# A change to a kernel

A Trainium2 kernel in Tile for eight cores. Each change is traced through the code before it is run; then its result is given, and at the end why.

## The inputs

From the reference program:

~~~python
kernel_name = 'mk_adj_preln_d2_adj_r2_c40eba'
_drawn_inputs = setup_float32
def setup_float32(seed: int=0):
    np.random.seed(seed)
    _w = jnp.asarray
    def _rec_inputs():
        import jax
        import jax.numpy as jnp
        _gk = jax.random.key(0)
        x = -0.0002037 + 1 * jax.random.normal(jax.random.fold_in(_gk, 1), (5000, 128), jnp.float32)
        _a = jax.random.bernoulli(jax.random.fold_in(_gk, 2), 0.0032, (5000, 5000))
        _af = _a.astype(jnp.float32)
        adj = _af
        return (x, adj)
    x, adj = _rec_inputs()
    def _L0_gnn_setup():
        import jax, jax.numpy as jnp
        import numpy as np
        N = 5000
        F = 128
        C = 16
        AL = 0.1
        EPS = 1e-12
        key = jax.random.key(0)
        k1, k2, k3, k4 = jax.random.split(key, 4)
        A = (jax.random.uniform(k1, (N, N)) > 0.99).astype(jnp.float32)
        x = jax.random.normal(k2, (N, F), dtype=jnp.float32)
        h0 = jax.random.normal(k3, (N, F), dtype=jnp.float32)
        labels = jax.random.randint(k4, (N,), 0, C)
        y = jax.nn.one_hot(labels, C, dtype=jnp.float32)
        return {'input': x, 'A': A, 'h0': h0, 'y': y}
    _L0_gnn_all = _L0_gnn_setup()
    _L0_gnn_in = {k: v for k, v in _L0_gnn_all.items() if k in ('h0', 'y')}
    del _L0_gnn_all
    def _L1_gnn_setup():
        import jax, jax.numpy as jnp
        import numpy as np
        N = 4096
        D = 128
        ALPHA = 0.2
        NEG_INF = -9000000000000000.0
        key = jax.random.key(0)
        k1, k2, k3, k4, k5, k6 = jax.random.split(key, 6)
        inputs = jax.random.normal(k1, (N, D), dtype=jnp.float32)
        adj = (jax.random.uniform(k2, (N, N)) < 32.0 / N).astype(jnp.float32)
        adj = jnp.maximum(adj, jnp.eye(N, dtype=jnp.float32))
        cmt_weight = jax.random.uniform(k3, (N, 1), dtype=jnp.float32)
        W = jax.random.normal(k4, (D, D), dtype=jnp.float32) * (1.0 / np.sqrt(D))
        a1 = jax.random.normal(k5, (D, 1), dtype=jnp.float32) * 0.1
        a2 = jax.random.normal(k6, (D, 1), dtype=jnp.float32) * 0.1
        return {'inputs': inputs, 'adj': adj, 'cmt_weight': cmt_weight, 'W': W, 'a1': a1, 'a2': a2}
    _L1_gnn_all = _L1_gnn_setup()
    _L1_gnn_in = {k: v for k, v in _L1_gnn_all.items() if k in ('cmt_weight', 'W', 'a1', 'a2')}
    del _L1_gnn_all
    return {'x': x, 'adj': adj, 'L0_gnn_h0': _L0_gnn_in['h0'], 'L0_gnn_y': _L0_gnn_in['y'], 'L1_gnn_cmt_weight': _L1_gnn_in['cmt_weight'], 'L1_gnn_W': _L1_gnn_in['W'], 'L1_gnn_a1': _L1_gnn_in['a1'], 'L1_gnn_a2': _L1_gnn_in['a2']}
def setup_float32(seed=0):
    import zlib
    import numpy as np
    out = dict(_drawn_inputs(seed))
    spreads = {}
    factors = {'L1_gnn_a1': 3.676}
    for name, (base, spread) in spreads.items():
        noise = np.random.default_rng([zlib.crc32(name.encode()), seed]).standard_normal(out[name].shape)
        drawn = base * np.exp(spread * noise) if base else spread * noise
        out[name] = jnp.asarray(drawn.astype(out[name].dtype))
    for name, factor in factors.items():
        out[name] = (out[name] * factor).astype(out[name].dtype)
    return out
def setup_inputs():
    return {k: jnp.asarray(v).astype(jnp.bfloat16) for k, v in setup_float32(0).items()}
~~~

## The kernel

This version passes the check below.

~~~python
import math
from contextlib import ExitStack
import concourse.bass as bass
from concourse import mybir
from concourse.libnrt import PhysicalAddress
from concourse.masks import make_identity
from concourse.replica_groups import get_dma_mask_from_physical, logical_to_physical_core_id
AF = mybir.ActivationFunctionType
ALU = mybir.AluOpType
AX = mybir.AxisListType
BF = mybir.dt.bfloat16
F32 = mybir.dt.float32
U16 = mybir.dt.uint16
ET = mybir.EngineType
N, D, C = 5000, 128, 16
NT, NB, P = 40, 5, 128
NR = 8
OWN = NB * P
LAST = N - OWN
JL = NT - NB
DUP = NT * P - N
PW = 136
HW_ = PW // 2
F0 = 40.0
RMAX = math.exp(0.8 * F0)
FSAFE = 39.0
EPS = 1e-5
TINY = 1e-30
RW = 64
E1 = 3
def input_shard_spec():
    return {}
def kernel(tc, ins, outs):
    nc = tc.nc
    V, S, G, T = nc.vector, nc.scalar, nc.gpsimd, nc.tensor
    x, adj, h0, y = ins["x"], ins["adj"], ins["L0_gnn_h0"], ins["L0_gnn_y"]
    W, a1, a2 = ins["L1_gnn_W"], ins["L1_gnn_a1"], ins["L1_gnn_a2"]
    out = outs[0]
    pid = nc.partition_id()
    base = nc.s_assert_within(pid * OWN - (pid // 7) * DUP, 0, LAST,
                              skip_runtime_bounds_check_because="4480 - 120 is the largest value, at pid 7")
    def rows(t):
        return t[bass.ds(base, OWN), :].rearrange("(b p) f -> p b f", p=P)
    with (
        tc.sbuf_pool(name="cst", bufs=1) as cst,
        tc.sbuf_pool(name="big", bufs=1) as big,
        tc.sbuf_pool(name="sml", bufs=2) as sml,
        tc.tile_pool(name="drm", bufs=1, space=bass.MemoryType.DRAM) as drm,
        ExitStack() as late,
        ExitStack() as early,
    ):
        xs = big.tile([P, NB, D], BF, name="xs")
        hown = cst.tile([P, NB, D], BF, name="hown")
        at = big.tile([P, NB, NT, P], BF, name="at")
        ph1 = early.enter_context(tc.sbuf_pool(name="ph1", bufs=1))
        h = ph1.tile([P, NT, D], BF, name="h")
        yt = cst.tile([P, NT, 32], BF, name="yt")
        wn = cst.tile([P, D], BF, name="wn")
        av = cst.tile([P, 2], BF, name="av")
        h0s = cst.tile([P, NB, D], BF, name="h0s")
        V.memset(yt[:], 0.0)
        mk = big.tile([P, NT, NB, P], BF, name="mk")
        an = mk[:].rearrange("p t b i -> p (t b i)")[:, NT * OWN - N:NT * OWN]
        with tc.manual_schedule(engines={ET.SP}):
            nc.sync.dma_start(out=xs[:], in_=rows(x))
            nc.sync.dma_start(out=yt[:, 0:JL, 0:C], in_=y[0:LAST + DUP, :].rearrange("(t p) c -> p t c", p=P))
            nc.sync.dma_start(out=yt[:, JL:NT, 0:C], in_=y[LAST:N, :].rearrange("(t p) c -> p t c", p=P))
            for lo, hi in ((0, 2048), (2048, N)):
                nc.sync.dma_start(out=an[:, lo:hi], in_=adj[bass.ds(base, P), lo:hi])
        G.dma_start(out=wn[:], in_=W[:, :])
        G.dma_start(out=av[:, 0:1], in_=a2[:, :])
        G.dma_start(out=av[:, 1:2], in_=a1[:, :])
        S.preload_act_table_set("natural_log_exp_and_others")
        def load_at(b):
            for lo, hi, c in ((0, JL, 0), (JL, NT, LAST)):
                nc.sync.dma_start_transpose(out=at[:, b, lo:hi, :], in_=adj[bass.ds(base + b * P, P), c:c + (hi - lo) * P])
        ident = cst.tile([P, P], BF, name="ident")
        tn = cst.tile([P, P], BF, name="tn")
        V.memset(tn[:], TINY * N / P)
        wide = cst.tile([P, 4 * P], BF, name="wide")
        V.memset(wide[:], 1.0)
        onesb = wide[:, 0:P]
        epst = cst.tile([P, 1], F32, name="epst")
        V.memset(epst[:], EPS)
        lnc = cst.tile([P, 2], F32, name="lnc")
        V.memset(lnc[:, 0:1], math.log(0.8))
        V.memset(lnc[:, 1:2], math.log(0.2))
        negone = cst.tile([P, 1], F32, name="negone")
        V.memset(negone[:], -1.0)
        val = cst.tile([P, NT], BF, name="val")
        V.memset(val[:], 1.0)
        V.memset(val[0:DUP, JL:JL + 1], 0.0)
        vdup = cst.tile([P, RW], BF, name="vdup")
        V.memset(vdup[:], 1.0)
        V.memset(vdup[0:DUP, :], 0.0)
        vown = cst.tile([P, NB], F32, name="vown")
        V.tensor_copy(out=vown[:], in_=val[:, bass.ds(pid * NB, NB)])
        y4 = cst.tile([P, 10, P], BF, name="y4")
        own4 = cst.tile([P, NB, P], BF, name="own4")
        wcat = cst.tile([P, D + 2], BF, name="wcat")
        xh = cst.tile([P, NB, D], F32, name="xh")
        x1 = cst.tile([P, NB, D], F32, name="x1")
        x1p = cst.tile([P, NB, D], F32, name="x1p")
        x1d = drm.tile([NB * P, D], F32, name="x1d")
        payf = [cst.tile([P, n, HW_], F32, name=f"payf{k}") for k, n in enumerate((E1, NB - E1))]
        every = [big.tile([P, NR, n, HW_], F32, name=f"every{k}") for k, n in enumerate((E1, NB - E1))]
        for t in payf:
            V.memset(t[:], 0.0)
        rrow = cst.tile([P, NB, P], BF, name="rrow")
        safe = cst.tile([1, 1], mybir.dt.int32, name="safe")
        free = at[:].rearrange("p b t i -> p (b t i)")
        gath = [free[:, 0:3072].rearrange("p (r b f) -> p r b f", r=NR, f=D),
                free[:, 3072:5120].rearrange("p (r b f) -> p r b f", r=NR, f=D)]
        gv = free[:, 5120:11520].rearrange("p (k n) -> p k n", n=NB * P)
        xwv = free[:, 11520:19200].rearrange("p (k n) -> p k n", n=NB * P)
        rlv = free[:, 19200:25600].rearrange("p (k n) -> p k n", n=NB * P)
        with tc.psum_pool(name="psA", bufs=1) as psA, tc.psum_pool(name="psS", bufs=1) as psS:
            def y_prep():
                for q0, q1 in ((0, 8), (8, 10)):
                    tp = psA.tile([P, 8, P], BF, name="acc", bufs=3)
                    for q in range(q0, q1):
                        T.transpose(tp[:, q - q0, :], yt[:, 4 * q:4 * q + 4, :].rearrange("p a c -> p (a c)"), ident[:])
                    S.activation(out=y4[:, q0:q1, :], in_=tp[:, 0:q1 - q0, :], func=AF.Copy)
                yown = cst.tile([P, NB, 4, 32], BF, name="yown")
                V.tensor_copy(out=yown[:], in_=yt[:, bass.ds(pid * NB, NB), None, :].to_broadcast([P, NB, 4, 32]))
                tp = psA.tile([P, 8, P], BF, name="acc", bufs=3)
                for b in range(NB):
                    T.transpose(tp[:, b, :], yown[:, b, :, :].rearrange("p a c -> p (a c)"), ident[:])
                S.activation(out=own4[:], in_=tp[:, 0:NB, :], func=AF.Copy)
            def w_prep():
                tp = psA.tile([P, 8, P], BF, name="acc", bufs=3)
                T.transpose(tp[:, 0, :], wn[:], ident[:])
                wt = cst.tile([P, P], BF, name="wt")
                V.tensor_copy(out=wt[:], in_=tp[:, 0, :])
                tpf = psA.tile([P, 2], F32, name="acc", bufs=3)
                T.matmul(tpf[:], lhsT=wt[:], rhs=av[:], start=True, stop=True)
                V.tensor_copy(out=wcat[:, 0:D], in_=wn[:])
                V.tensor_copy(out=wcat[:, D:D + 2], in_=tpf[:])
                T.matmul(tpf[0:1, 0:1], lhsT=wcat[:, D:D + 1], rhs=wcat[:, D:D + 1], start=True, stop=True)
                V.tensor_scalar(out=safe[:], in0=tpf[0:1, 0:1], scalar1=FSAFE * FSAFE / D, scalar2=None, op0=ALU.is_le)
            def a_prep(q):
                tp = psA.tile([P, 8, P], BF, name="acc", bufs=3)
                for k in range(8):
                    j = 8 * q + k
                    c = j * P if j < JL else LAST + (j - JL) * P
                    T.transpose(tp[:, k, :], an[:, c:c + P], ident[:])
                V.tensor_copy(out=at[:, 0, 8 * q:8 * q + 8, :], in_=tp[:])
            def warm(n):
                wm = psA.tile([P, 512], F32, name="acc", bufs=3)
                for _ in range(n):
                    T.matmul(wm[:, 0:P], lhsT=ident[:], rhs=onesb, start=True, stop=True)
            def ln_own():
                st = sml.tile([P, NB, 6], F32, name="st")
                for t in range(NB):
                    V.bn_stats(out=st[:, t, :], in_=xs[:, t, :])
                mv = sml.tile([P, 4, NB], F32, name="mv")
                s, d, m2, _ = (mv[:, k, :] for k in range(4))
                V.tensor_tensor(out=d, in0=st[:, :, 1], in1=st[:, :, 4], op=ALU.subtract)
                V.tensor_tensor(out=m2, in0=st[:, :, 2], in1=st[:, :, 5], op=ALU.add)
                V.tensor_tensor(out=s, in0=st[:, :, 1], in1=st[:, :, 4], op=ALU.add)
                V.tensor_tensor(out=d, in0=d, in1=d, op=ALU.mult)
                V.scalar_tensor_tensor(out=m2, in0=d, scalar=32.0, in1=m2, op0=ALU.mult, op1=ALU.add)
                rs = sml.tile([P, NB], F32, name="rs")
                S.activation(out=rs[:], in_=m2, func=AF.Ln, scale=1.0 / D, bias=epst[:])
                S.activation(out=rs[:], in_=rs[:], func=AF.Exp, scale=-0.5)
                V.tensor_tensor(out=rs[:], in0=rs[:], in1=vown[:], op=ALU.mult)
                nmr = sml.tile([P, NB], F32, name="nmr")
                V.scalar_tensor_tensor(out=nmr[:], in0=s, scalar=-0.5, in1=rs[:], op0=ALU.mult, op1=ALU.mult)
                for t in range(NB):
                    if t < 3:
                        V.tensor_scalar(out=hown[:, t, :], in0=xs[:, t, :], scalar1=rs[:, t:t + 1],
                                        scalar2=nmr[:, t:t + 1], op0=ALU.mult, op1=ALU.add)
                    else:
                        S.activation(out=hown[:, t, :], in_=xs[:, t, :], func=AF.Relu,
                                     scale=rs[:, t:t + 1], bias=nmr[:, t:t + 1])
                V.tensor_scalar(out=hown[:, 0:3, :], in0=hown[:, 0:3, :], scalar1=0.0, scalar2=None, op0=ALU.max)
            LAG = 3
            WARM = 5
            FILL = (8, 8, 8, 4)
            THIRDS = ((0, 3, 6), (3, 6, 18), (6, 10, 32))
            tiles = {}
            rsums = psA.tile([P, 8, RW], F32, name="rsums")
            def scores(b, t, mid=lambda: None):
                q0, q1, _ = THIRDS[t]
                ss = ph1.tile([P, 16, P], BF, name="ss", bufs=LAG + 3)
                ab = ph1.tile([P, 16, P], BF, name="ab", bufs=LAG + 1)
                tiles[b, t] = ss, ab
                sp = [psS.tile([P, 2, 4, P], F32, name=f"sp{k}") for k in range(2)]
                def half(k):
                    for q in range(q0, q1):
                        for g in range(2):
                            o = 64 * k + 32 * g
                            T.matmul(sp[k][:, g, q - q0, :], lhsT=y4[o:o + 32, q, :], rhs=own4[o:o + 32, b, :],
                                     start=True, stop=True, tile_position=(o, 0))
                    S.activation(out=ss[:, 0:4 * (q1 - q0), :].rearrange("p (q g) i -> p g q i", g=4)[:, 2 * k:2 * k + 2, :, :],
                                 in_=sp[k][:, :, 0:q1 - q0, :], func=AF.Copy)
                half(0)
                mid()
                half(1)
            def share(b, t):
                q0, q1, p0 = THIRDS[t]
                return q0, q1, p0 + 4 * (b == NB - 1 and t == 2)
            def mult(b, t):
                q0, q1, p0 = share(b, t)
                ss, ab = tiles[b, t]
                n, k = 4 * (q1 - q0), p0 - 4 * q0
                G.tensor_tensor(out=ss[:, k:n, :], in0=ss[:, k:n, :], in1=at[:, b, p0:4 * q1, :], op=ALU.mult)
                V.tensor_tensor(out=ss[:, 0:k, :], in0=ss[:, 0:k, :], in1=at[:, b, 4 * q0:p0, :], op=ALU.mult)
            def absol(b, t):
                q0, q1, _ = THIRDS[t]
                ss, ab = tiles[b, t]
                n = 4 * (q1 - q0)
                V.tensor_scalar(out=ab[:, 0:n, :].bitcast(U16), in0=ss[:, 0:n, :].bitcast(U16),
                                scalar1=0x7FFF, scalar2=None, op0=ALU.bitwise_and)
            def prod(b, t):
                q0, q1, _ = THIRDS[t]
                ss, ab = tiles[b, t]
                if t == 0:
                    tiles[b] = psA.tile([P, 512], F32, name="acc", bufs=3)
                for j in range(4 * q0, 4 * q1):
                    T.matmul(tiles[b][:, 0:D], lhsT=ss[:, j - 4 * q0, :], rhs=h[:, j, :], start=(j == 0), stop=(j == NT - 1))
            def rowsum(b, t):
                q0, q1, _ = THIRDS[t]
                ss, ab = tiles[b, t]
                for j in range(4 * q0, 4 * q1):
                    T.matmul(rsums[:, b, :], lhsT=ab[:, j - 4 * q0, :], rhs=vdup[:] if j == JL else onesb[:, 0:RW], start=(j == 0), stop=(j == NT - 1))
            def chain(b):
                cb, rsum = tiles[b], rsums[:, b, :]
                acc = cb[:, 0:D]
                wp = cb[:, D:2 * D + 2]
                usum = cb[:, 2 * D + 2:2 * D + 3]
                ztp = cb[:, 264:264 + P // 2].bitcast(BF)
                ri = sml.tile([P, 1], F32, name="ri", bufs=3)
                st = sml.tile([P, 6], F32, name="st2", bufs=3)
                mv = sml.tile([P, 2], F32, name="mv2", bufs=3)
                rs = sml.tile([P, 1], F32, name="rs2", bufs=3)
                rs8 = sml.tile([P, 2], F32, name="rs8", bufs=3)
                ln = sml.tile([P, 1], F32, name="ln", bufs=3)
                rsb = sml.tile([P, 1], BF, name="rsb", bufs=3)
                z = sml.tile([P, D], BF, name="z", bufs=3)
                zt = sml.tile([P, P], BF, name="zt", bufs=3)
                r = sml.tile([P, 1], F32, name="r", bufs=3)
                dd = sml.tile([P, 1], F32, name="dd", bufs=3)
                dg = sml.tile([P, P], BF, name="dg", bufs=NB)
                pk, bb = (0, b) if b < E1 else (1, b - E1)
                pay = payf[pk][:].bitcast(BF)
                pf = payf[pk][:, bb, D // 2 + 1:D // 2 + 4]
                def s0():
                    V.tensor_scalar(out=ri[:], in0=rsum[:, 0:1], scalar1=1e-12, scalar2=1.0 / 0.9, op0=ALU.max, op1=ALU.mult)
                def s1():
                    V.reciprocal(out=ri[:], in_=ri[:])
                def s2():
                    V.scalar_tensor_tensor(out=x1[:, b, :], in0=acc, scalar=ri[:], in1=xh[:, b, :],
                                           op0=ALU.mult, op1=ALU.add)
                    nc.sync.dma_start(out=x1d[b * P:(b + 1) * P, :], in_=x1[:, b, :])
                def s3():
                    V.bn_stats(out=st[:], in_=x1[:, b, :])
                def s4():
                    V.bn_aggr(out=mv[:], in_=st[:])
                def s4a():
                    S.activation(out=ln[:], in_=mv[:, 1:2], func=AF.Ln, bias=epst[:])
                    S.activation(out=rs[:], in_=ln[:], func=AF.Exp, scale=-0.5)
                    S.activation(out=rs8[:, 0:1], in_=ln[:], func=AF.Exp, scale=-0.5, bias=lnc[:, 0:1])
                    S.activation(out=rs8[:, 1:2], in_=ln[:], func=AF.Exp, scale=-0.5, bias=lnc[:, 1:2])
                    if b > 0:
                        S.activation(out=rsb[:], in_=ln[:], func=AF.Exp, scale=-0.5)
                def s5():
                    V.tensor_scalar(out=z[:], in0=x1[:, b, :], scalar1=mv[:, 0:1], scalar2=0.0, op0=ALU.subtract, op1=ALU.max)
                def s5a():
                    if b == 0:
                        V.tensor_tensor(out=rsb[:], in0=rs[:], in1=vown[:, b:b + 1], op=ALU.mult)
                        V.tensor_tensor(out=rs[:], in0=rs[:], in1=vown[:, b:b + 1], op=ALU.mult)
                def s6():
                    T.transpose(ztp, z[:], ident[:])
                def s6a():
                    V.tensor_copy(out=zt[:], in_=ztp)
                def s7():
                    T.matmul(wp, lhsT=zt[:], rhs=wcat[:], start=True, stop=True)
                    T.matmul(usum, lhsT=z[:], rhs=rsb[:], start=True, stop=True)
                def s7r():
                    S.activation(out=r[:], in_=wp[:, D + 1:D + 2], func=AF.Exp, scale=rs8[:, 0:1])
                def s7b():
                    S.activation(out=dd[:], in_=wp[:, D:D + 1], func=AF.Exp, scale=rs8[:, 1:2])
                    S.activation(out=pf[:, 1:2], in_=wp[:, D:D + 1], func=AF.Exp, scale=rs8[:, 0:1])
                    S.activation(out=pf[:, 0:1], in_=wp[:, D:D + 1], func=AF.Copy, scale=rs[:])
                    S.activation(out=pf[:, 2:3], in_=usum, func=AF.Copy)
                    if b > 0:
                        S.activation(out=pay[:, bb, D:D + 1], in_=dd[:], func=AF.Copy)
                def s7a():
                    V.tensor_scalar(out=pay[:, bb, 0:D], in0=wp[:, 0:D], scalar1=rs[:], scalar2=dd[:], op0=ALU.mult, op1=ALU.mult)
                    if b == 0:
                        V.tensor_scalar(out=pay[:, bb, D:D + 1], in0=dd[:], scalar1=vown[:, b:b + 1], scalar2=None, op0=ALU.mult)
                def s8():
                    V.tensor_scalar(out=r[:], in0=r[:], scalar1=RMAX, scalar2=None, op0=ALU.min)
                    V.tensor_scalar(out=dg[:], in0=ident[:], scalar1=r[:], scalar2=None, op0=ALU.mult)
                dgs.append(dg)
                return dict(s0=s0, s1=s1, s2=s2, s3=s3, s4=s4, s4a=s4a, s5=s5, s5a=s5a, s6=s6, s6a=s6a, s7=s7, s7a=s7a,
                            s7r=s7r, s7b=s7b, s8=s8)
            dgs = []
            WHEN = {(1, "v"): ["s0"], (1, "a"): ["s1"], (1, "b"): ["s2"], (1, "c"): ["s3"], (2, "v"): ["s4"], (2, "a"): ["s5"],
                    (3, "m"): ["s4a"], (3, "v"): ["s5a"], (4, "m"): ["s6"], (4, "v"): ["s6a"], (5, "m"): ["s7", "s7r", "s7b"],
                    (5, "v"): ["s8", "s7a"]}
            def run(b, *names):
                for n in names:
                    if n in steps[b]:
                        steps[b].pop(n)()
            def rows_of_r(b0, b1):
                if b0 == 0:
                    tiles["rp"] = psS.tile([P, 2, 4, P], F32, name="sp1")
                rp = tiles["rp"][:].rearrange("p g q i -> p (g q) i")
                for b in range(b0, b1):
                    T.matmul(rp[:, b, :], lhsT=onesb, rhs=dgs[b][:], start=True, stop=True)
                S.activation(out=rrow[:, b0:b1, :], in_=rp[:, b0:b1, :], func=AF.Copy)
            steps = {}
            live = {}
            def slot(i, name):
                for b, i0 in live.items():
                    if (i - i0, name) in WHEN:
                        run(b, *WHEN[i - i0, name])
            def mask(b, t):
                lo, hi = 4 * THIRDS[t][0], 4 * THIRDS[t][1]
                V.tensor_scalar(out=mk[:, lo:hi, b, :], in0=at[:, b, lo:hi, :], scalar1=0.0, scalar2=None, op0=ALU.is_gt)
            def gprep(b, eng):
                eng.tensor_tensor(out=gv[:, 0:NR, b * P:(b + 1) * P], in0=mk[:, 4::NB, b, :],
                                  in1=rrow[:, b, None, :].to_broadcast([P, NR, P]), op=ALU.mult)
                eng.tensor_tensor(out=gv[:, NR:NR + 2, b * P:(b + 1) * P], in0=mk[:, 3 * NB + 2::4 * NB, b, :],
                                  in1=rrow[:, b, None, :].to_broadcast([P, 2, P]), op=ALU.mult)
            with tc.manual_schedule(engines={ET.PE, ET.Activation, ET.DVE, ET.Pool, ET.SP}):
                make_identity(nc, ident[:])
                ln_own()
                y_prep()
                w_prep()
                a_prep(0)
                a_prep(1)
                with tc.collective(replica_groups=[list(range(8))], shared_outs=[h[:]], sems=1) as ch:
                    ch.remote_dma_broadcast_einops(h[:].rearrange("p (r b) f -> p r b f", r=NR), hown[:],
                                                   remote_sem=ch.sems[0], repeat="R p b f -> S p R b f")
                    ch.wait_inc(ch.sems[0], 16, acquire=[h[:]])
                load_at(1)
                nc.sync.dma_start(out=h0s[:], in_=rows(h0))
                for b in range(2, NB):
                    load_at(b)
                order = [(b, t) for b in range(NB) for t in range(3)]
                def send(k):
                    cc.remote_dma_broadcast_einops(every[k][:], payf[k][:], remote_sem=cc.sems[k], repeat="R p b f -> S p R b f")
                last = len(order)
                made = summed = 0
                for i in range(last + 1):
                    lag = LAG if i < 10 else 2 if i < last else 1
                    done = []
                    while made < min(i - lag + 1, last):
                        done.append(order[made])
                        made += 1
                    def mid():
                        slot(i, "m")
                        for d in done:
                            prod(*d)
                    if i < last:
                        scores(*order[i], mid=mid)
                        if i < 2:
                            for q in ((2,), (3, 4))[i]:
                                a_prep(q)
                        if i < 4:
                            warm(FILL[i])
                        while summed < i - (2 if i < 12 else 1):
                            rowsum(*order[summed])
                            summed += 1
                    else:
                        mid()
                    if i == 3:
                        V.scalar_tensor_tensor(out=xh[:], in0=h0s[:], scalar=0.1, in1=xs[:], op0=ALU.mult, op1=ALU.add)
                    slot(i, "p")
                    slot(i, "v")
                    slot(i, "e")
                    if 1 <= i < last + 1:
                        absol(*order[i - 1])
                    if i == last:
                        while summed < last:
                            rowsum(*order[summed])
                            summed += 1
                    slot(i, "a")
                    if i < last:
                        mult(*order[i])
                    slot(i, "b")
                    if 1 <= i < last + 1 and order[i - 1][0] < 4:
                        mask(*order[i - 1])
                    slot(i, "c")
                    for b, t in done:
                        if t == 2:
                            live[b], steps[b] = i, chain(b)
                    slot(i, "q")
                    if i == last - 2:
                        cc = late.enter_context(tc.collective(
                            replica_groups=[list(range(8))], shared_outs=[t[:] for t in every] + gath, sems=4))
                run(2, "s6", "s6a", "s7", "s7r", "s7b", "s8", "s7a")
                send(0)
                run(3, "s4", "s5", "s4a", "s6")
                run(4, "s0", "s1", "s2", "s3")
                run(3, "s6a")
                rows_of_r(0, 3)
                warm(8)
                gprep(0, G)
                run(4, "s4", "s5", "s4a")
                run(3, "s7", "s7r", "s7b")
                warm(4)
                mask(4, 0)
                run(4, "s6", "s6a")
                run(3, "s8", "s7a")
                warm(4)
                run(4, "s7", "s7r", "s7b")
                rows_of_r(3, 4)
                warm(8)
                run(4, "s8")
                rows_of_r(4, 5)
                run(4, "s7a")
                send(1)
                gprep(1, G)
                gprep(2, G)
                warm(14)
            nc.sync.dma_start(out=x1p[:], in_=x1d[:].rearrange("(p b) f -> p b f", b=NB))
        with tc.psum_pool(name="ps2", bufs=1, reuse_waits="tile") as ps2:
            for k in range(2):
                cc.wait_inc(cc.sems[k], 16, acquire=[every[k][:]])
            accs = [ps2.tile([P, 512], F32, name=f"accs{b}") for b in range(NB)]
            started = set()
            rr = rrow[:].rearrange("p b i -> p (b i)")
            ut = cst.tile([P, 2], F32, name="ut")
            utb = cst.tile([P, P], BF, name="utb")
            def gather_rows(w, k, r, t, bs=range(NB), stop=False):
                for b in bs:
                    T.matmul(accs[b][:, 0:D + 1], lhsT=w[:, b::NB], rhs=every[k][:].bitcast(BF)[:, r, t, 0:D + 1],
                             start=(b not in started), stop=stop)
                    started.add(b)
            def weights(w, k, r, t):
                V.tensor_scalar(out=w, in0=rr, scalar1=every[k][:, r, t, D // 2 + 2:D // 2 + 3], scalar2=1.0,
                                op0=ALU.mult, op1=ALU.max)
            def edges(k, r, t):
                return mk[:, r * NB + k * E1 + t, :, :].rearrange("p b i -> p (b i)")
            def share_out():
                own, pool, act = [], [], []
                for k, n in enumerate((E1, NB - E1)):
                    for r in range(NR):
                        for t in range(n):
                            if k * E1 + t == 4 or (k * E1 + t == 2 and r in (3, 7)):
                                act.append((k, r, t))
                            elif k * E1 + t == 1 or (k and r in (1, 4, 6)):
                                pool.append((k, r, t))
                            else:
                                own.append((k, r, t))
                ev = []
                td, tp, ta = 0, 5000, 6000
                for m, x in enumerate(act):
                    ev.append((2600 + 1500 * m if not x[0] else 3900 + 350 * m, "pem", x))
                    ta = max(ta, 4500 * x[0]) + 813
                    ev.append((ta - 813, "act", x))
                    ev.append((ta + 200, "pe", x))
                n, wait = 0, None
                def mask_last(td):
                    if wait is None:
                        return td
                    ev.append((td, "tt", wait))
                    ev.append((td + 402 + 150, "pe", wait))
                    return td + 402
                while own or pool:
                    n += 1
                    if pool and (not own or tp < td + 1500):
                        x, mine = pool.pop(0), False
                    else:
                        x, mine = own.pop(0), True
                    ev.append((td, "ts", x))
                    td = mask_last(td + 296)
                    wait = x if mine else None
                    if not mine:
                        tp = max(tp, td + 150)
                        ev.append((tp, "pool", x))
                        tp += 1349
                        ev.append((tp + 150, "pe", x))
                    if n in (1, 3, 4, 5):
                        ev.append((td, {1: "m1", 3: "m2", 4: "g3", 5: "g4"}[n], None))
                        td += 800 if n > 3 else 500
                    if n == 22:
                        ev.append((td, "u", None))
                        td += 500
                mask_last(td)
                ev.sort(key=lambda z: z[0])
                return ev
            with tc.manual_schedule(engines={ET.PE, ET.Activation, ET.DVE, ET.Pool}):
                ev = share_out()
                left = sum(e[1] == "pe" for e in ev)
                held, ends = {}, []
                nx = nr = 0
                done = set()
                for _, what, x in ev:
                    if x is None:
                        assert what != "g4" or "m2" in done
                        done.add(what)
                    if what == "ts":
                        held[x] = xwv[:, nx % 12, :]
                        nx += 1
                        weights(held[x], *x)
                    elif what in ("tt", "pool"):
                        jt = x[1] * NB + x[0] * E1 + x[2]
                        assert (jt < 12 or "m1" in done) and (jt < 24 or "m2" in done)
                        (V if what == "tt" else G).tensor_tensor(out=held[x], in0=held[x], in1=edges(*x), op=ALU.mult)
                    elif what == "act":
                        assert done >= {"g3", "g4"}
                        k, r, t = x
                        held[x] = rlv[:, nr, :]
                        nr += 1
                        S.activation(out=held[x], in_=gv[:, r if k else NR + r // 4, :], func=AF.Relu,
                                     scale=every[k][:, r, t, D // 2 + 2:D // 2 + 3], bias=negone[:])
                    elif what == "pem":
                        assert done >= {"m1", "m2"}
                        gather_rows(edges(*x), *x)
                    elif what in ("g3", "g4"):
                        gprep(int(what[1]), V)
                    elif what in ("m1", "m2"):
                        mask(4, int(what[1]))
                    elif what == "u":
                        for k in range(2):
                            V.tensor_reduce(out=ut[:, k:k + 1], in_=every[k][:, :, :, D // 2 + 3], axis=AX.XY, op=ALU.add)
                        V.tensor_tensor(out=ut[:, 0:1], in0=ut[:, 0:1], in1=ut[:, 1:2], op=ALU.add)
                        V.tensor_scalar(out=utb[:], in0=onesb, scalar1=ut[:, 0:1], scalar2=TINY, op0=ALU.mult, op1=ALU.mult)
                    else:
                        left -= 1
                        if left == 8:
                            for b in range(NB):
                                T.matmul(accs[b][:, 0:D], lhsT=utb[:], rhs=wn[:], start=False, stop=False)
                                T.matmul(accs[b][:, D:D + 1], lhsT=tn[:], rhs=onesb[:, 0:1], start=False, stop=False)
                        if left < 5:
                            ends.append((held[x], x))
                        else:
                            gather_rows(held[x], *x)
                for bs in (range(0, 3), range(3, NB)):
                    for w, x in ends:
                        gather_rows(w, *x, bs=bs, stop=w is ends[-1][0])
            rd = cst.tile([P, NB], F32, name="rd")
            with tc.manual_schedule(engines={ET.Activation, ET.DVE}):
                for k, (b0, b1) in enumerate(((0, 3), (3, 5))):
                    nu = [sml.tile([P, D], F32, name="nu", bufs=3) for _ in range(b0, b1)]
                    for b in range(b0, b1):
                        V.reciprocal(out=rd[:, b:b + 1], in_=accs[b][:, D:D + 1])
                    for b in range(b0, b1):
                        S.activation(out=nu[b - b0][:], in_=accs[b][:, 0:D], func=AF.Relu, scale=rd[:, b:b + 1])
                    for b in range(b0, b1):
                        V.tensor_tensor(out=gath[k][:, 0, b - b0, :], in0=nu[b - b0][:], in1=x1p[:, b, :], op=ALU.add)
            for arm in tc.SwitchCoreId([ET.Pool], n=128):
                rank = arm.logical % NR
                first = arm.logical - rank
                home = logical_to_physical_core_id(first, arm.node_id_4)
                for k in range(2):
                    if rank:
                        pa = PhysicalAddress.from_phys(home, node_id=arm.node_id_4)
                        cc.remote_dma(gath[k][:, rank, :, :], gath[k][:, 0, :, :], remote_sem=cc.sems[2 + k], pid=pa.pnc,
                                      routing_id=pa.rid, dma_engine_mask=get_dma_mask_from_physical(arm.pa.phys, home))
                    else:
                        come = sum(get_dma_mask_from_physical(logical_to_physical_core_id(first + r, arm.node_id_4), home).bit_count()
                                   for r in range(1, NR))
                        cc.wait_inc(cc.sems[2 + k], come, acquire=[gath[k]])
            for k, (b0, b1) in enumerate(((0, 3), (3, 5))):
                nb = b1 - b0
                eng = (nc.sync, nc.scalar)[k]
                eng.dma_start(out=out[0:7 * 640, :].rearrange("(r p b) f -> p r b f", r=7, b=NB)[:, :, b0:b1, :],
                              in_=gath[k][:, 0:7, :, :])
                eng.dma_start(out=out[LAST + DUP:N, :].rearrange("(p b) f -> p b f", b=NB)[:, b0:b1, :],
                              in_=gath[k][DUP // NB:P, 7, :, :])
        late.close()
        early.close()
        ok = nc.values_load(safe[0:1, 0:1], min_val=0, max_val=1)
        with tc.If(ok == 0):
            guarded(tc, nc, base, adj, out, x1, wcat, ident, epst, free, mk[:].rearrange("p t b i -> p (t b i)"))
def guarded(tc, nc, base, adj, out, x1, wcat, ident, epst, m1, m2):
    V, S, G, T = nc.vector, nc.scalar, nc.gpsimd, nc.tensor
    with (
        tc.sbuf_pool(name="gs", bufs=1) as gs,
        tc.sbuf_pool(name="gt", bufs=2) as gt,
        tc.psum_pool(name="gp", bufs=1) as gp,
    ):
        own = gs.tile([P, NB, HW_], F32, name="own")
        alls = gs.tile([P, NR, NB, HW_], F32, name="alls")
        res = gs.tile([P, NB, D], BF, name="res")
        allr = m1[:, 20160:25280].rearrange("p (r b f) -> p r b f", r=NR, f=D)
        f1 = gs.tile([P, NB], F32, name="f1")
        idf = gs.tile([P, P], F32, name="idf")
        V.tensor_copy(out=idf[:], in_=ident[:])
        onesf = gs.tile([P, P], F32, name="onesf")
        V.memset(onesf[:], 1.0)
        V.memset(own[:], 0.0)
        for b in range(NB):
            st = gt.tile([P, 6], F32, name="gst")
            V.bn_stats(out=st[:], in_=x1[:, b, :])
            mv = gt.tile([P, 2], F32, name="gmv")
            V.bn_aggr(out=mv[:], in_=st[:])
            rs = gt.tile([P, 1], F32, name="grs")
            S.activation(out=rs[:], in_=mv[:, 1:2], func=AF.Ln, bias=epst[:])
            S.activation(out=rs[:], in_=rs[:], func=AF.Exp, scale=-0.5)
            z = gt.tile([P, D], F32, name="gz")
            V.tensor_scalar(out=z[:], in0=x1[:, b, :], scalar1=mv[:, 0:1], scalar2=rs[:], op0=ALU.subtract, op1=ALU.mult)
            zb = gt.tile([P, D], BF, name="gzb")
            V.tensor_scalar(out=zb[:], in0=z[:], scalar1=0.0, scalar2=None, op0=ALU.max)
            tp = gp.tile([P, P], BF, name="gtp")
            T.transpose(tp[:], zb[:], ident[:])
            zt = gt.tile([P, P], BF, name="gzt")
            V.tensor_copy(out=zt[:], in_=tp[:])
            wp = gp.tile([P, D + 2], F32, name="gwp")
            T.matmul(wp[:], lhsT=zt[:], rhs=wcat[:], start=True, stop=True)
            V.tensor_copy(out=own[:].bitcast(BF)[:, b, 0:D], in_=wp[:, 0:D])
            V.tensor_copy(out=own[:, b, D // 2 + 1:D // 2 + 2], in_=wp[:, D:D + 1])
            V.tensor_copy(out=f1[:, b:b + 1], in_=wp[:, D + 1:D + 2])
        inc = nc.gpsimd.remote_dma_broadcast_local_sem_inc
        with tc.collective(replica_groups=[list(range(8))], shared_outs=[alls[:], allr], sems=4) as c:
            c.remote_dma_broadcast_einops(alls[:], own[:], remote_sem=c.sems[0], local_sem=c.sems[1],
                                          repeat="R p b f -> S p R b f")
            c.wait_inc(c.sems[1], inc, acquire_for_writing=[own[:]], block_collective=True)
            c.wait_inc(c.sems[0], 16, acquire=[alls[:]])
            f2 = m1[:, 5120:5120 + 2 * N].bitcast(F32)
            for jt in range(NT):
                dg = gt.tile([P, P], F32, name="gdg")
                V.tensor_scalar(out=dg[:], in0=idf[:], scalar1=alls[:, jt // NB, jt % NB, D // 2 + 1:D // 2 + 2],
                                scalar2=None, op0=ALU.mult)
                fp = gp.tile([P, P], F32, name="gfp")
                T.matmul(fp[:], lhsT=onesf[:], rhs=dg[:], start=True, stop=True)
                lo = jt * P if jt < JL else LAST + (jt - JL) * P
                S.activation(out=f2[:, lo:lo + P], in_=fp[:], func=AF.Copy)
            e = m2[:, 0:2 * N].bitcast(F32)
            am = m2[:, 2 * N:4 * N].bitcast(F32)
            an = m1[:, 15120:15120 + N]
            wf = m2[:, 4 * N:4 * N + NT * P]
            w = wf.rearrange("p (t i) -> p t i", i=P)
            V.memset(w, 0.0)
            for b in range(NB):
                nc.sync.dma_start(out=an, in_=adj[bass.ds(base + b * P, P), :])
                V.tensor_scalar(out=e, in0=f2, scalar1=f1[:, b:b + 1], scalar2=None, op0=ALU.add)
                V.scalar_tensor_tensor(out=e, in0=e, scalar=0.2, in1=e, op0=ALU.mult, op1=ALU.max)
                V.tensor_scalar(out=am, in0=an, scalar1=0.0, scalar2=None, op0=ALU.is_gt)
                V.tensor_tensor(out=e, in0=e, in1=am, op=ALU.mult)
                V.tensor_scalar(out=am, in0=am, scalar1=1.0, scalar2=9e15, op0=ALU.subtract, op1=ALU.mult)
                V.tensor_tensor(out=e, in0=e, in1=am, op=ALU.add)
                m = gt.tile([P, 1], F32, name="gm")
                V.tensor_reduce(out=m[:], in_=e, axis=AX.X, op=ALU.max)
                V.tensor_scalar(out=m[:], in0=m[:], scalar1=-1.0, scalar2=None, op0=ALU.mult)
                sums = gt.tile([P, 2], F32, name="gsum")
                S.activation(out=wf[:, 0:JL * P], in_=e[:, 0:JL * P], func=AF.Exp, bias=m[:],
                             accum_out=sums[:, 0:1])
                S.activation(out=wf[:, JL * P + DUP:NT * P], in_=e[:, JL * P:N], func=AF.Exp, bias=m[:],
                             accum_out=sums[:, 1:2])
                V.tensor_tensor(out=sums[:, 0:1], in0=sums[:, 0:1], in1=sums[:, 1:2], op=ALU.add)
                V.reciprocal(out=sums[:, 0:1], in_=sums[:, 0:1])
                acc = gp.tile([P, D], F32, name="gacc")
                for q in range(0, NT, 8):
                    tp = gp.tile([P, 8, P], BF, name="gtp8")
                    for k in range(8):
                        T.transpose(tp[:, k, :], w[:, q + k, :], ident[:])
                    wt = gt.tile([P, 8, P], BF, name="gwt")
                    V.tensor_copy(out=wt[:], in_=tp[:])
                    for k in range(8):
                        jt = q + k
                        T.matmul(acc[:], lhsT=wt[:, k, :], rhs=alls[:].bitcast(BF)[:, jt // NB, jt % NB, 0:D],
                                 start=(jt == 0), stop=(jt == NT - 1))
                nu = gt.tile([P, D], F32, name="gnu")
                S.activation(out=nu[:], in_=acc[:], func=AF.Relu, scale=sums[:, 0:1])
                V.tensor_tensor(out=res[:, b, :], in0=nu[:], in1=x1[:, b, :], op=ALU.add)
            c.remote_dma_broadcast_einops(allr, res[:], remote_sem=c.sems[2], local_sem=c.sems[3],
                                          repeat="R p b f -> S p R b f")
            c.wait_inc(c.sems[3], inc, acquire_for_writing=[res[:]], block_collective=True)
            c.wait_inc(c.sems[2], 16, acquire=[allr])
        nc.sync.dma_start(out=out[0:7 * 640, :].rearrange("(r b p) f -> p r b f", r=7, b=NB), in_=allr[:, 0:7, :, :])
        nc.sync.dma_start(out=out[LAST + P:N, :].rearrange("(b p) f -> p b f", p=P), in_=allr[:, 7, 1:NB, :])
        nc.sync.dma_start(out=out[LAST + DUP:LAST + P, :], in_=allr[DUP:P, 7, 0, :])
~~~

## The check

Each version is built for the chip and then run in the instruction-level simulator with its race detector on. The run must end, and the outputs must be finite and agree with the reference within bounds. A version can fail by a data race, a semaphore race, a deadlock, NaN or inf, wrong values, a read of memory that it has not written, or a refusal by the build. The simulator fills memory that was never written with NaN and refuses most reads of bytes that still belong to an earlier tile. Tile gives a tile its slot at its first write; tiles of one tag take their slots in the order in which the code first writes them, while other ready work may be reordered; a deadlock over slots is found when the kernel is built.

## Change 1, to the kernel above

~~~diff
--- before.py
+++ after.py
@@ -455,6 +455,18 @@
                     ev.append((ta - 813, "act", x))
                     ev.append((ta + 200, "pe", x))
                 n, wait = 0, None
+                early = pool[:3]
+                ta = 0
+                for x in early:
+                    ev.append((ta, "relu", x))
+                    ev.append((ta + 1626, "made", x))
+                    ta += 1626
+                pool = pool[3:]
+                for m, x in enumerate(early):
+                    tp = max(tp, 1626 * (m + 1) + 200)
+                    ev.append((tp, "pool", x))
+                    tp += 1349
+                    ev.append((tp + 150, "pe", x))
                 def mask_last(td):
                     if wait is None:
                         return td
@@ -478,7 +490,7 @@
                     if n in (1, 3, 4, 5):
                         ev.append((td, {1: "m1", 3: "m2", 4: "g3", 5: "g4"}[n], None))
                         td += 800 if n > 3 else 500
-                    if n == 22:
+                    if n == 16:
                         ev.append((td, "u", None))
                         td += 500
                 mask_last(td)
@@ -498,6 +510,12 @@
                         held[x] = xwv[:, nx % 12, :]
                         nx += 1
                         weights(held[x], *x)
+                    elif what == "relu":
+                        k, r, t = x
+                        held[x] = xwv[:, nx % 12, :]
+                        nx += 1
+                        S.activation(out=held[x], in_=rr, func=AF.Relu, scale=every[k][:, r, t, D // 2 + 2:D // 2 + 3], bias=negone[:])
+                        S.activation(out=held[x], in_=held[x], func=AF.Copy, bias=1.0)
                     elif what in ("tt", "pool"):
                         jt = x[1] * NB + x[0] * E1 + x[2]
                         assert (jt < 12 or "m1" in done) and (jt < 24 or "m2" in done)
@@ -509,6 +527,8 @@
                         nr += 1
                         S.activation(out=held[x], in_=gv[:, r if k else NR + r // 4, :], func=AF.Relu,
                                      scale=every[k][:, r, t, D // 2 + 2:D // 2 + 3], bias=negone[:])
+                    elif what == "made":
+                        pass
                     elif what == "pem":
                         assert done >= {"m1", "m2"}
                         gather_rows(edges(*x), *x)
@@ -536,14 +556,24 @@
                         gather_rows(w, *x, bs=bs, stop=w is ends[-1][0])
             rd = cst.tile([P, NB], F32, name="rd")
             with tc.manual_schedule(engines={ET.Activation, ET.DVE}):
-                for k, (b0, b1) in enumerate(((0, 3), (3, 5))):
-                    nu = [sml.tile([P, D], F32, name="nu", bufs=3) for _ in range(b0, b1)]
-                    for b in range(b0, b1):
-                        V.reciprocal(out=rd[:, b:b + 1], in_=accs[b][:, D:D + 1])
-                    for b in range(b0, b1):
-                        S.activation(out=nu[b - b0][:], in_=accs[b][:, 0:D], func=AF.Relu, scale=rd[:, b:b + 1])
-                    for b in range(b0, b1):
-                        V.tensor_tensor(out=gath[k][:, 0, b - b0, :], in0=nu[b - b0][:], in1=x1p[:, b, :], op=ALU.add)
+                nu = [cst.tile([P, D], F32, name=f"nu{b}") for b in range(NB)]
+                def inverse(b):
+                    V.reciprocal(out=rd[:, b:b + 1], in_=accs[b][:, D:D + 1])
+                def total(b):
+                    V.tensor_tensor(out=gath[b // 3][:, 0, b % 3, :], in0=nu[b][:], in1=x1p[:, b, :], op=ALU.add)
+                def relu(b):
+                    S.activation(out=nu[b][:], in_=accs[b][:, 0:D], func=AF.Relu, scale=rd[:, b:b + 1])
+                for b in range(3):
+                    inverse(b)
+                    relu(b)
+                total(0)
+                inverse(3)
+                relu(3)
+                total(1)
+                inverse(4)
+                relu(4)
+                for b in (2, 3, 4):
+                    total(b)
             for arm in tc.SwitchCoreId([ET.Pool], n=128):
                 rank = arm.logical % NR
                 first = arm.logical - rank
~~~

### Trace

1. The diff, hunk by hunk.
 - In `share_out`: a local `early = pool[:3]`, `ta = 0`, new events "relu" and "made", early "pool" and "pe" events, and a shortened `pool`.
 - "u" moves from `n == 22` to `n == 16` (`ut`, `utb`, both `every` tiles).
 - The dispatch gains "relu": two ScalarE ACTIVATEs into an `xwv` slot, sharing the `nx` counter.
 - "made" does nothing.
 - The last block: `nu` becomes five `cst` tiles, and the order of reciprocal, Relu and add changes.

2. Names. Does `early = pool[:3]` break the later `early.close()`? The assignment is inside `def share_out()`, so it is local and the ExitStack is untouched. `ta = 0` follows the `act` loop, so every "act" event keeps its time. `tp` is still 5000 there.

3. Lists. `act` holds (0,3,2), (0,7,2) and eight of k=1, t=1: 10. `pool` holds (0,r,1) for eight r, then (1,r,0) for r in 1, 4, 6: 11. `own` is 19. The early three are (0,0,1), (0,1,1), (0,2,1), called E0 to E2. Their relus fall at 0, 1626, 3252, their pools at 5000, 6349, 7698, their pes at 6499, 7848, 9197. `tp` becomes 9047. The loop now makes 27 trips, and each tile still gets exactly one "pe": 10 + 3 + 27 = 40.

4. The loop by hand, with own tiles x1 to x19 and the remaining pool tiles P4 to P11.
 - n=1: ts x1 at 0, m1 at 296, td 796.
 - n=2: ts x2 at 796, tt x1 at 1092.
 - n=3: ts x3 at 1494, m2 at 2192.
 - n=4: ts x4 at 2692, g3 at 3390.
 - n=5: ts x5 at 4190, g4 at 4888.
 - n=6, 7, 8: ts at 5688, 6386, 7084.
 - n=9: 9047 < 7782 + 1500, so P4 gets its ts at 7782, pool at 9047 and pe at 10546.
 - Middle, n=16: ts x13 at 11462, then "u" at 12160.
 - Last, n=27: P11 has ts at 18032 and pe at 20403.

5. Do the asserts hold? The early pools have jt = 1, 6, 11, all below 12. P4 has jt 16 and runs after m1. The first own tile at 12 or above is x6 = (0,2,2), with jt 12, long after m1. x10 = (0,5,0), with jt 25, follows m2. The first "pem" is at 2600, after m2 at 2192. The first "act" is at 6000, after g4 at 4888. g4 follows m2. All hold.

6. Does a shared ring of 12 overwrite a tile before its matmul? Allocations in order: E0 s0, x1 s1 (E0 was appended first and the sort is stable), x2 s2, x3 s3, E1 s4, x4 s5, E2 s6, x5 s7, x6 s8, x7 s9, x8 s10, P4 s11. Reuse: x9 takes s0 at 8480, after E0's pe at 6499. P6 takes s4 at 10468, after E1's 7848. x13 takes s6 at 11462, after E2's 9197. x16 takes s11 at 14648, after P4's 10546. P9 takes s0 at 15346, after x9's 9624. x19 takes s4 at 17334, after P6's 13244. P11 takes s5 at 18032, after x12's 12310. Each gather stands before the overwrite in the event list, so Tile sees a plain write-after-read and orders it.

7. The deferred five (`left < 5`) are P9, x18, x19, P10, P11, in slots 0, 3, 4, 2, 5. No allocation follows P11, so nothing overwrites them before the closing loops.

8. Is `utb` written before its matmul? `left == 8` is reached at the pe of 15496, while "u" is at 12160. `ut` reads both `every` tiles, and both `cc.wait_inc(..., acquire=[every[k][:]])` stand before the block. Moving "u" earlier is safe.

9. Who writes the new Relu's inputs? `rr` views all of `rrow`, completed by `rows_of_r(4, 5)` in the previous block. `every[0]` is acquired, and `negone` is memset. The output slot lies in `free[:, 11520:19200]`, bytes of `at` blocks 2 and 3. Their masks and products were traced in the first block; masks of block 4 read from element 20480. The scale is an fp32 [P,1] operand, as at "act".

10. Value: Relu(e·r − 1), then a Copy with `bias=1.0`, gives max(e·r, 1), which is what `weights` computes. The Trainium skill's ScalarE page gives func(scale·in + bias) and says scale and bias may be immediates. The skill's page on the ScalarE activation tables says Copy gets its own operand handling in the back end, which leaves a small doubt about the immediate. The extra bf16 rounding of e·r − 1 precedes a bf16 result anyway, so the error stays of the same order. The in-place read-after-write on ScalarE is a tracked dependency with a semaphore; both functions are filler members of the active set.

11. GpSimd then reads the ScalarE-written slot and `edges`, both in SBUF, so that operand is legal. The dependency runs S to G to PE in trace order. Can the in-order queues form a cycle? Every wait points backwards in one event list, so none can.

12. Accumulation: `started` still makes the first matmul of each bank the only start. The first PE event is x1's at 1644. The stop stays on the last of `ends`. The number of addends is unchanged.

13. The last block. `nu{b}` are five separate 512-byte tiles; growth is 2560 bytes in `cst` less 1536 in `sml`. No slot is reused. VectorE order: inverse 0, 1, 2 are followed by total 0, inverse 3, total 1, inverse 4, totals 2, 3, 4. ScalarE runs Relu 0 to 4. Relu(b) needs only inverse(b), and total(b) only relu(b), so no cycle exists. `gath[b // 3][:, 0, b % 3, :]` gives (0,0), (0,1), (0,2), (1,0), (1,1), the same five places. `rd` columns are separate.

14. PSUM: each `accs[b]` has a bank of its own. VectorE reads column D before ScalarE reads the same bank, ordered through `rd`. Inverse(3) waits for the second closing loop, which works on other banks than those being drained. No collision follows.

15. Forecast: the riskiest new access is the ScalarE write into the shared `xwv` ring, closed by E0's pe at 6499 preceding the reuse of slot 0 at 8480. What remains is doubt about the Copy immediate. A pass is expected.

Verdict before the run: it passes the check (chance of passing: 87 in 100).

### Result

The version passed the check.

## Why change 1 passed

A near version read memory that it had not written, or went out of bounds:

~~~text
concourse.bass_interp.WorkerFailure: Worker process crashed during simulation: 1 (exit code 1), 2 (exit code 1), 3 (exit code 1), 4 (exit code 1), 5 (exit code 1), 6 (exit code 1), 7 (exit code 1), 8 (exit code 1)
Worker 1 raised RuntimeError: Attempt to read data for sbuf tensor utb_1355 (id: 133) accessed memory that's uninitialized
(The other workers' errors are in this exception's `raised`, and on stderr.)
~~~

From that version to this one:

~~~diff
--- before.py
+++ after.py
@@ -491,5 +491,5 @@
                         ev.append((td, {1: "m1", 3: "m2", 4: "g3", 5: "g4"}[n], None))
                         td += 800 if n > 3 else 500
-                    if n == 22:
+                    if n == 16:
                         ev.append((td, "u", None))
                         td += 500
@@ -557,12 +557,22 @@
             rd = cst.tile([P, NB], F32, name="rd")
             with tc.manual_schedule(engines={ET.Activation, ET.DVE}):
-                for k, (b0, b1) in enumerate(((0, 3), (3, 5))):
-                    nu = [sml.tile([P, D], F32, name="nu", bufs=3) for _ in range(b0, b1)]
-                    for b in range(b0, b1):
-                        V.reciprocal(out=rd[:, b:b + 1], in_=accs[b][:, D:D + 1])
-                    for b in range(b0, b1):
-                        S.activation(out=nu[b - b0][:], in_=accs[b][:, 0:D], func=AF.Relu, scale=rd[:, b:b + 1])
-                    for b in range(b0, b1):
-                        V.tensor_tensor(out=gath[k][:, 0, b - b0, :], in0=nu[b - b0][:], in1=x1p[:, b, :], op=ALU.add)
+                nu = [cst.tile([P, D], F32, name=f"nu{b}") for b in range(NB)]
+                def inverse(b):
+                    V.reciprocal(out=rd[:, b:b + 1], in_=accs[b][:, D:D + 1])
+                def total(b):
+                    V.tensor_tensor(out=gath[b // 3][:, 0, b % 3, :], in0=nu[b][:], in1=x1p[:, b, :], op=ALU.add)
+                def relu(b):
+                    S.activation(out=nu[b][:], in_=accs[b][:, 0:D], func=AF.Relu, scale=rd[:, b:b + 1])
+                for b in range(3):
+                    inverse(b)
+                    relu(b)
+                total(0)
+                inverse(3)
+                relu(3)
+                total(1)
+                inverse(4)
+                relu(4)
+                for b in (2, 3, 4):
+                    total(b)
             for arm in tc.SwitchCoreId([ET.Pool], n=128):
                 rank = arm.logical % NR
~~~

The risk is the moved "u" event, which is the only writer of `utb`. The PE branch reads it at `if left == 8:` in `T.matmul(accs[b][:, 0:D], lhsT=utb[:], ...)`. One sorted event list fixes the program order, so "u" must come before the PE event that brings `left` to 8. That rule comes from the code, and the message confirms it.

`pool = pool[3:]` cuts the loop from 30 trips to 27. In the original kernel "u" at `n == 22` stands at 14338, with eleven "pe" events still to come. In the near version the same condition puts "u" at 15544, while `left == 8` is already reached at x15's PE event, 14996. The matmul is then traced before any write of `utb`, and the run says so: "sbuf tensor utb_1355 ... accessed memory that's uninitialized".

With `if n == 16:` "u" stands at 12160 and `left == 8` at 15496, so the write precedes the read by 3336 of the model's units. Moving it earlier breaks no dependency: "u" reads `every`, `onesb` and constants, and `cc.wait_inc(cc.sems[k], 16, acquire=[every[k][:]])` stands before the whole block.

The message names the tensor but not the reading instruction; these matmuls are the only printed readers of `utb`.

The trace in hindsight. The forecast was right. Step 8 decided it: it sets "u" at 12160 against the PE event of 15496, and both numbers recount, as do the trips in step 4, the ring slots in step 6 and the five deferred tiles in step 7. Step 15, however, ranked the shared `xwv` ring as the riskiest access. The near version's run shows that the place where this event schedule actually broke was `utb`, which step 8 closed in three sentences without asking whether `n == 22` would have failed. The result settles the doubt left open in steps 10 and 15, whether the build and the simulator accept the immediate bias on Copy. The chip was not run.

To carry over. When a change takes trips out of a loop that builds an event list, recompute where each event tied to a fixed trip number lands against the event, tied to a count of remaining work, that reads its result.
